# A change to a kernel

A Trainium2 kernel in raw Bass. Each change is traced through the code before it is run; then its result is given, and at the end why.

## The inputs

The reference program's inputs, by name, type and shape:

~~~text
x: float32 [16, 256, 128]
ctx_1024: float32 [16, 1601, 128]
L0_attn_Wqk: float32 [128, 256]
L0_attn_bqk: float32 [256]
L0_attn_Wv: float32 [128, 128]
L0_attn_bv: float32 [128]
L0_attn_Wn: float32 [128, 16]
L0_attn_bn: float32 [16]
L0_attn_Wo: float32 [128, 128]
L0_attn_bo: float32 [128]
L0_xattn_Wq: float32 [128, 128]
L0_xattn_Wk: float32 [128, 128]
L0_xattn_Wv: float32 [128, 128]
L0_xattn_Wo: float32 [128, 128]
L0_ffn_wqkv: float32 [2, 128, 1536]
L0_ffn_q_scale: float32 [2, 64]
L0_ffn_k_scale: float32 [2, 64]
L0_ffn_wo: float32 [2, 512, 128]
L0_ffn_ln_g: float32 [2, 128]
L0_ffn_ln_b: float32 [2, 128]
L0_ffn_w1: float32 [2, 128, 682]
L0_ffn_b1: float32 [2, 682]
L0_ffn_w2: float32 [2, 341, 128]
L0_ffn_b2: float32 [2, 128]
~~~

## The kernel

This version passes the check below. Parts that the changes do not touch are left out, as marked.

~~~python
from contextlib import ExitStack
import concourse.bass as bass
from concourse import mybir
from concourse.bass import ds
F32 = mybir.dt.float32
BF16 = mybir.dt.bfloat16
I32 = mybir.dt.int32
ALU = mybir.AluOpType
ACT = mybir.ActivationFunctionType
AX = mybir.AxisListType
P = 128
B, S, D = 16, 256, 128
T = B * S
H, HD = 16, 8
HG, HL = 4, 4
PARTS = 3
COMBOS = PARTS * PARTS
ROWS = COMBOS * HD
PAIR_DMAS = 2 * COMBOS
CTX = 1601
ST = (CTX + P - 1) // P
CTXP = ST * P
KCH = CTXP // HG
VCH = [(0, 4), (4, 7), (7, 10), (10, 13)]
CH = 512
NCH = T // CH
FH, FD = 8, 64
# ... lines 28 to 33 left out
class Own:
    def __init__(self, eng, sem, per):
        self.eng, self.sem, self.per, self.base, self.n = eng, sem, per, 0, 0
    def turn(self, i):
        assert self.n in (0, self.per), (self.n, self.per)
        self.base, self.n = i * self.per, 0
# ... lines 40 to 43 left out
    def wait(self, n=None):
        self.eng.wait_ge(self.sem, self.base + (self.n if n is None else n))
def layer_norm(nc, tag, norms, src, dst, loads=(), zeros=(), gain=None, source=None,
# ... lines 47 to 51 left out
    with ExitStack() as ctx:
        sb = lambda name, shape, dt: ctx.enter_context(nc.sbuf_tensor(f"{tag}_{name}", shape, dt))
        ps = lambda name, shape: ctx.enter_context(nc.psum_tensor(f"{tag}_{name}", shape, F32))
        sem = lambda name: ctx.enter_context(nc.semaphore(f"{tag}_{name}"))
# ... lines 56 to 62 left out
        at = [slice(n * CH, (n + 1) * CH) for n in range(NCH)]
# ... lines 64 to 67 left out
        block = ctx.enter_context(nc.Block())
        if loads or source is not None:
            @block.sync
            def _(sp):
                if source is not None:
                    for n in range(NCH):
                        sp.dma_start(src[:, at[n]], source[:, at[n]]).then_inc(arrived[n], 16)
                for tile, dram in loads:
                    sp.dma_start(tile, dram).then_inc(landed, 16)
                if loads:
                    sp.wait_ge(landed, 16 * len(loads))
        if zeros:
            @block.gpsimd
            def _(pool):
                for n, ap in enumerate(zeros):
                    pool.memset(ap, 0.0).then_inc(cleared, 1)
                    pool.wait_ge(cleared, n + 1)
# ... lines 85 to 126 left out
        def _(dve):
            def refine(g):
                done = (run * NG + g) * 3
# ... lines 130 to 183 left out
def retention_project(nc, zT, w, qp, kp, vtok, q9, k9, packed):
    with ExitStack() as ctx:
        sb = lambda name, shape, dt=F32: ctx.enter_context(nc.sbuf_tensor(f"r_{name}", shape, dt))
        ps = lambda name, shape: ctx.enter_context(nc.psum_tensor(f"r_{name}", shape, F32))
        sem = lambda name: ctx.enter_context(nc.semaphore(f"r_{name}"))
# ... lines 189 to 192 left out
        psq = [ps(f"psq{u}", [P, CH]) for u in range(2)]
        psk = [ps(f"psk{u}", [P, CH]) for u in range(2)]
        psn = [ps(f"psn{u}", [P, CH]) for u in range(2)]
        psv = [ps(f"psv{u}", [P, CH]) for u in range(2)]
        h_ready, projected, neg_bn = sem("h_ready"), sem("projected"), sem("neg_bn")
        n_exp, k_ready, hi_ready, mid_ready = sem("n_exp"), sem("k_ready"), sem("hi_ready"), sem("mid_ready")
        q_ready, v_ready, rest, last = sem("q_ready"), sem("v_ready"), sem("rest"), sem("last")
        nbn = sb("nbn", [P, 1])
        block = ctx.enter_context(nc.Block())
# ... lines 202 to 209 left out
        def _(sp):
            for m in range(2):
                sp.wait_ge(last, 2 * m + 2)
                stack_pair(sp, m, qp, kp, q9[m], k9[m], packed[m])
            for m in range(2):
                sp.wait_ge(packed[m], PAIR_DMAS * 16)
        @block.tensor
        def _(pe):
            def chunk(n, u):
                pe.wait_ge(h_ready, n + 1)
                if not isinstance(n, int):
                    pe.wait_ge(k_ready, n - 1)
                    pe.wait_ge(v_ready, n - 1)
                pe.matmul(psn[u][:, :], w["wn"][:, :], hc[u][:, :], start=True, stop=True)
                pe.matmul(psq[u][:, :], w["wq"][:, :], hc[u][:, :], start=True, stop=True)
                pe.matmul(psk[u][:, :], w["wk"][:, :], hc[u][:, :], start=True, stop=True)
                for t in range(CH // P):
                    ins = pe.matmul(psv[u][:, t * P:(t + 1) * P], hc[u][:, t * P:(t + 1) * P],
                                    w["wv"][:, :], start=True, stop=True)
                ins.then_inc(projected, 1)
            chunks(pe, chunk)
        @block.gpsimd
        def _(pool):
            def chunk(n, u):
                if not isinstance(n, int):
                    pool.wait_ge(projected, n - 1)
                pool.tensor_copy(hc[u][:, :], zT[:, ds(n * CH, CH)]).then_inc(h_ready, 1)
            chunks(pool, chunk)
# ... lines 238 to 257 left out
        def _(dve):
            with dve.Fori(0, NCH // 2) as i:
                for u in range(2):
# ... lines 261 to 263 left out
                    dve.scalar_tensor_tensor(q32[u][:, :], psq[u][:, :], w["bq"][:, 0:1], inv_n[u][:, :],
                                             ALU.add, ALU.mult).then_inc(q_ready, 1)
                    dve.tensor_tensor(vtok[:, ds(n * (CH // P), CH // P), :],
                                      psv[u][:, :].rearrange("p (t n) -> p t n", n=P),
                                      w["bv"][:, :].unsqueeze(1).broadcast_to([P, CH // P, P]),
                                      ALU.add).then_inc(v_ready, 1)
                    for m, (x, parts) in enumerate(((k32[u], kp), (q32[u], qp))):
                        dve.wait_ge(hi_ready, 2 * n + m + 1)
                        dve.tensor_tensor(x[:, :], x[:, :], parts[:, 0, at], ALU.subtract).then_inc(rest, 1)
                    for m, (x, parts) in enumerate(((k32[u], kp), (q32[u], qp))):
                        dve.wait_ge(mid_ready, 2 * n + m + 1)
                        dve.tensor_tensor(parts[:, 2, at], x[:, :], parts[:, 1, at], ALU.subtract).then_inc(last, 1)
def retention(nc, xT, w, qp, kp, vtok, causal, q9, k9, vb, packed):
    with ExitStack() as ctx:
        sb = lambda name, shape, dt=F32: ctx.enter_context(nc.sbuf_tensor(f"a_{name}", shape, dt))
        ps = lambda name, shape: ctx.enter_context(nc.psum_tensor(f"a_{name}", shape, F32))
        sem = lambda name: ctx.enter_context(nc.semaphore(f"a_{name}"))
        m0 = [sb(f"m0{r}", [P, HL, S]) for r in range(2)]
        m1 = [sb(f"m1{r}", [P, HL, P]) for r in range(2)]
        oT = [sb(f"oT{u}", [P, S]) for u in range(2)]
# ... lines 284 to 291 left out
        mixed, o_ready, out_ready, added = sem("mixed"), sem("o_ready"), sem("out_ready"), sem("added")
        block = ctx.enter_context(nc.Block())
# ... lines 294 to 301 left out
        def _(sp):
            with sp.Fori(0, B // 4 - 1) as i:
                for w2 in range(2):
                    sp.wait_ge(score1, (2 * i + w2 + 1) * 2 * HG)
                    stack_pair(sp, 2 * i + w2 + 2, qp, kp, q9[w2], k9[w2], packed[w2])
        @block.gpsimd
        def _(pool):
            def turn(n, w4):
                if not isinstance(n, int) or n >= 2:
                    pool.wait_ge(mixed, (n - 1) * HG)
                for g in range(HG):
                    lo = g * HL * HD
                    ins = pool.tensor_copy(vb[w4 % 2][:, :, g, :, HD * g:HD * (g + 1)],
                                           vtok[:, ds(2 * n, 2), lo:lo + HL * HD].rearrange("p t (h d) -> p t h d", h=HL))
                ins.then_inc(v_ready, 1)
            turns(pool, turn)
        @block.tensor
        def _(pe):
            def project_out(n, u):
                pe.wait_ge(o_ready, n + 1)
                pe.matmul(psy[:, 0:S], w["wo"][:, :], oT[u][:, :], start=True, stop=True).then_inc(out_ready, 1)
            def turn(n, w4):
# ... lines 324 to 336 left out
                def mix(g):
                    c = n * HG + g
                    if g == 0:
                        pe.wait_ge(v_ready, n + 1)
                    pe.wait_ge(masked0, c + 1)
                    pe.wait_ge(copied, c + 1)
                    for h in range(HL):
                        pe.matmul(pso[32 * h:32 * h + 32, u * S:(u + 1) * S], vb[u][:, 0, g, h, :], m0[g % 2][:, h, :],
                                  start=(g == 0), stop=False)
                    pe.wait_ge(masked1, c + 1)
                    for h in range(HL):
                        ins = pe.matmul(pso[32 * h:32 * h + 32, u * S + P:(u + 1) * S], vb[u][:, 1, g, h, :],
                                        m1[g % 2][:, h, :], start=False, stop=(g == HG - 1))
                    ins.then_inc(mixed, 1)
# ... lines 351 to 364 left out
        def _(dve):
            def add(n):
                dve.wait_ge(out_ready, n + 1)
                at = ds(n * S, S)
                dve.scalar_tensor_tensor(xT[:, at], psy[:, 0:S], w["bo"][:, 0:1], xT[:, at],
                                         ALU.add, ALU.add).then_inc(added, 1)
            def turn(n, w4):
                for g in range(HG):
                    c = n * HG + g
                    dve.wait_ge(score0, c + 1)
                    dve.tensor_tensor(m0[g % 2][:, :, 0:P], ps0[g % 2][:, :, :], diagonal,
                                      ALU.mult).then_inc(masked0, 1)
                    dve.wait_ge(score1, c + 1)
                    dve.tensor_tensor(m1[g % 2][:, :, :], ps1[g % 2][:, :, :], diagonal,
                                      ALU.mult).then_inc(masked1, 1)
                    if g == 1 and (not isinstance(n, int) or n > 0):
                        add(n - 1)
            turns(dve, turn)
            add(B - 1)
        @block.scalar
        def _(act):
            def turn(n, w4):
                u = w4 % 2
                for g in range(HG):
                    c = n * HG + g
                    act.wait_ge(score_full, c + 1)
                    act.activation(m0[g % 2][:, :, P:S], ps_full[g % 2][:, :, :], ACT.Copy).then_inc(copied, 1)
# ... lines 392 to 660 stand in the diff
    UNIT = [(0, (0, 1, 2, 3)), (0, (4, 5, 6, 7)), (1, (0, 1)), (1, (2, 3)), (1, (4, 5)), (1, (6, 7))]
    KEYS = [(0, P), (WINDOW, S)]
    NEWTON = 12
    QK = 2 * FH
    with ExitStack() as ctx:
        sb = lambda name, shape, dt=F32: ctx.enter_context(nc.sbuf_tensor(f"{tag}_{name}", shape, dt))
        ps = lambda name, shape: ctx.enter_context(nc.psum_tensor(f"{tag}_{name}", shape, F32))
        sem = lambda name: ctx.enter_context(nc.semaphore(f"{tag}_{name}"))
        hs, qz, prob = cleared
        tabA, tabB = sb("tabA", [P, 2, 2, FD]), sb("tabB", [P, 2, 2, FD])
# ... lines 671 to 682 left out
        oT = sb("oT", [P, FH // 2, S])
# ... lines 684 to 687 left out
        pss = [ps(f"pss{r}", [P, CH]) for r in range(2)]
        pso = ps("pso", [P, FH // 2, S])
        ready, shifted, qk_projected, squared = sem("ready"), sem("shifted"), sem("qk_projected"), sem("squared")
        v_projected, v_ready, summed, raw_ready = sem("v_projected"), sem("v_ready"), sem("summed"), sem("raw_ready")
        straight, halved = sem("straight"), sem("halved")
        joined, newton, scaled = sem("joined"), sem("newton"), [sem(f"scaled{t}") for t in range(2)]
        flipped, placed, scored, masked = sem("flipped"), sem("placed"), sem("scored"), sem("masked")
        negated, exped, inverted, normed = sem("negated"), sem("exped"), sem("inverted"), sem("normed")
        turned, copied, valued, o_ready = sem("turned"), sem("copied"), sem("valued"), sem("o_ready")
        placed_k, out_ready, added = sem("placed_k"), sem("out_ready"), sem("added")
        block = ctx.enter_context(nc.Block())
        def exists(n):
            return not isinstance(n, int) or 0 <= n < B
        def at_least(eng, sem, value):
            if not isinstance(value, int) or value > 0:
                eng.wait_ge(sem, value)
# ... lines 704 to 728 left out
        def _(pool):
# ... lines 730 to 736 left out
            def join(n, u, t):
                if exists(n):
                    pool.wait_ge(halved, (2 * n + t) * 2 + 2)
                    pool.wait_ge(straight, 2 * n + t + 1)
                    pool.tensor_tensor(direct[u][t][:, :, :], direct[u][t][:, :, :], turned_half[t][:, :, :],
                                       ALU.add).then_inc(joined, 1)
# ... lines 743 to 749 left out
            def turn(n, u):
                for s in range(NSU):
                    if s == 3:
                        turn_halves(n + 2, 0)
                        join(n + 2, u, 0)
                        turn_halves(n + 2, 1)
                    if s == 4:
                        join(n + 2, u, 1)
                        scale_keys(n + 2, u, 0)
                        scale_keys(n + 2, u, 1)
            pool.wait_ge(ready, 2)
            turns(pool, turn)
        @block.tensor
        def _(pe):
# ... lines 764 to 775 left out
            def project_v(n, u, t):
                if exists(n):
# ... lines 778 to 781 left out
                    pe.matmul(psvy[:, :], hs[u][:, t * P:(t + 1) * P], w["wqkv"][:, 2 * INNER:3 * INNER],
                              start=True, stop=True).then_inc(v_projected, 1)
# ... lines 784 to 794 left out
            def score(n, u, s):
                if exists(n):
                    blk, heads = UNIT[s]
                    nh, lo, hi = keys_of(s)
                    if s == 0:
                        pe.wait_ge(placed, 4 * n + 4)
                        pe.wait_ge(placed_k, 2 * n + 2)
                    at_least(pe, masked, n * NSU + s - 1)
                    for m, h in enumerate(heads):
                        ins = pe.matmul(scores_of(pss[s % 2], s)[:, m, :], qz[u][:, h, blk * P:(blk + 1) * P],
                                        kT[u][:, h // 2, lo:hi], start=True, stop=True)
                    ins.then_inc(scored, 1)
# ... lines 807 to 835 left out
            def turn(n, u):
# ... lines 837 to 856 left out
        def _(dve):
# ... lines 858 to 926 left out
            def add(n):
# ... lines 928 to 931 left out
            def turn(n, u):
# ... lines 933 to 965 left out
        def _(act):
# ... lines 967 to 980 left out
            def place(n, u, t):
# ... lines 982 to 986 left out
                for e in range(2):
                    rows = slice(64 * e, 64 * e + 64)
# ... lines 989 to 1008 left out
            def turn(n, u):
# ... lines 1010 to 1029 left out
def gated_unit(nc, tag, zT, hs, w, xT=None, out=None):
    with ExitStack() as ctx:
        sb = lambda name, shape, dt=F32: ctx.enter_context(nc.sbuf_tensor(f"{tag}_{name}", shape, dt))
        ps = lambda name, shape: ctx.enter_context(nc.psum_tensor(f"{tag}_{name}", shape, F32))
        sem = lambda name: ctx.enter_context(nc.semaphore(f"{tag}_{name}"))
# ... lines 1035 to 1040 left out
        down, added = sem("down"), sem("added")
        summed, stored = (sem("summed"), sem("stored")) if out is not None else (None, None)
        block = ctx.enter_context(nc.Block())
        if out is not None:
            @block.sync
            def _(sp):
                for n in range(NCH):
                    sp.wait_ge(summed, n + 1)
                    sp.dma_start(out[:, n * CH:(n + 1) * CH], xT[:, n * CH:(n + 1) * CH]).then_inc(stored, 16)
                sp.wait_ge(stored, 16 * NCH)
# ... lines 1051 to 1057 left out
        def _(pe):
# ... lines 1059 to 1067 left out
            def narrow(n, u):
                pe.wait_ge(gate_ready, HC * (n + 1))
                if not isinstance(n, int) or n > 0:
                    pe.wait_ge(added, n)
# ... lines 1072 to 1084 left out
        def _(act):
            with act.Fori(0, NCH) as n:
                for c in range(HC):
                    act.wait_ge(up, HC * n + c + 1)
                    act.activation(gelu[c][:, :], psg[c][:, :], ACT.Gelu,
                                   bias=w["b1"][:, HC + c:HC + c + 1]).then_inc(gelu_ready, 1)
        @block.vector
        def _(dve):
            def add(n):
                dve.wait_ge(down, n + 1)
                at = ds(n * CH, CH)
                dve.scalar_tensor_tensor(zT[:, at], psy[:, :], w["b2"][:, 0:1], zT[:, at],
                                         ALU.add, ALU.add).then_inc(added, 1)
                if out is not None:
                    dve.wait_ge(added, n + 1)
                    dve.tensor_tensor(xT[:, at], xT[:, at], zT[:, at], ALU.add).then_inc(summed, 1)
            def shift_by_bias(n):
                at = ds(n * CH, CH)
                dve.tensor_scalar(hs[:, at], hs[:, at], w["ln_b"][:, 0:1], None, ALU.add).then_inc(affine, 1)
            def chunk(n, u):
                for c in range(HC):
                    dve.wait_ge(gelu_ready, HC * n + c + 1)
                    dve.scalar_tensor_tensor(gated[u][c][:, :], psa[c][:, :], w["b1"][:, c:c + 1], gelu[c][:, :],
                                             ALU.add, ALU.mult).then_inc(gate_ready, 1)
# ... lines 1109 to 1115 left out
def build(nc, a, out):
    with ExitStack() as ctx:
        sb = lambda name, shape, dt=F32: ctx.enter_context(nc.sbuf_tensor(name, shape, dt))
        xT = sb("xT", [P, T])
        zT = sb("zT", [P, T])
# ... lines 1121 to 1123 left out
        norms = {"ones_mean": ones_mean, "eps": eps, "pick": pick, "runs": 0, "sems": [
            ctx.enter_context(nc.semaphore(f"norm_{n}")) for n in (
                "mean_ready", "centered", "square_ready", "var_ready", "log_ready", "guess_ready", "newton",
                "spread", "normed")]}
        made = ctx.enter_context(nc.semaphore("made"))
        with nc.Block() as block:
            @block.vector
            def _(dve):
                dve.memset(pick[:, :], 0.0).then_inc(made, 1)
                dve.wait_ge(made, 1)
                for c in range(4):
                    dve.memset(pick[32 * c:32 * c + 1, :], 1.0).then_inc(made, 1)
                dve.memset(ones_mean[:, :], 1.0 / D)
                dve.memset(eps[:, :], 1e-5).then_inc(made, 1)
                dve.wait_ge(made, 6)
        with ExitStack() as c1:
            w, loads = tiles_for(nc, c1, "w1", {
# ... lines 1141 to 1144 left out
            s1 = lambda name, shape, dt=F32: c1.enter_context(nc.sbuf_tensor(name, shape, dt))
            q9, k9 = ([s1(f"{x}9{m}", [P, H, 2 * S], BF16) for m in range(2)] for x in "qk")
            vb = [s1(f"vb{u}", [P, 2, HG, HL, 32]) for u in range(2)]
            layer_norm(nc, "n1", norms, xT, zT, loads,
                       [x[64:P, :, :].bitcast(F32) for x in (*q9, *k9)] + [x[:, :, :, :, :] for x in vb],
                       source=a["x"])
            qp, kp = s1("qp", [P, PARTS, T], BF16), s1("kp", [P, PARTS, T], BF16)
            vtok = s1("vtok", [P, T // P, D])
            packed = [c1.enter_context(nc.semaphore(f"packed{m}")) for m in range(2)]
            retention_project(nc, zT, w, qp, kp, vtok, q9, k9, packed)
            retention(nc, xT, w, qp, kp, vtok, w["causal"], q9, k9, vb, packed)
        with ExitStack() as c2:
            w, loads = tiles_for(nc, c2, "w2", {
# ... lines 1158 to 1174 stand in the diff
                w, more = tiles_for(nc, c3, f"w3{l}", {
                    "wqkv": (a["f_wqkv"][l], [P, 3 * INNER]), "wo": (a["f_wo"][l], [P, FH // 2, D]),
                    "cosine": (a["cosine"], [P, 2, 2, FD]), "sine": (a["sine"], [P, 2, 2, FD]),
                    "scales": (a["f_scales"][l], [P, 2, FD]), "scales_turned": (a["f_scales_turned"][l], [P, 2, FD]),
                    "window": (a["window"], [P, 2, S]), "identity": (a["identity"], [P, P]),
                    "ln_g": (a["f_ln_g"][l], [P, 1]), "ln_b": (a["f_ln_b"][l], [P, 1]),
                    "w1": (a["f_w1"][l], [P, 2 * HC * P]), "b1": (a["f_b1"][l], [P, 2 * HC]),
                    "w2": (a["f_w2"][l], [P, HC, D]), "b2": (a["f_b2"][l], [P, 1])})
                ws.append(w)
                loads += more
# ... lines 1185 to 1197 left out
                    gated_unit(nc, f"g{l}", zT, hs, w, xT, out)
def tiles_for(nc, ctx, tag, table):
    tiles = {k: ctx.enter_context(nc.sbuf_tensor(f"{tag}_{k}", shape, F32)) for k, (_, shape) in table.items()}
    return tiles, [(tiles[k][tuple(slice(None) for _ in shape)], dram) for k, (dram, shape) in table.items()]
def layouts(x, ctx_1024, L0_attn_Wqk, L0_attn_bqk, L0_attn_Wv, L0_attn_bv, L0_attn_Wn, L0_attn_bn, L0_attn_Wo,
            L0_attn_bo, L0_xattn_Wq, L0_xattn_Wk, L0_xattn_Wv, L0_xattn_Wo, L0_ffn_wqkv, L0_ffn_q_scale,
            L0_ffn_k_scale, L0_ffn_wo, L0_ffn_ln_g, L0_ffn_ln_b, L0_ffn_w1, L0_ffn_b1, L0_ffn_w2, L0_ffn_b2):
    import numpy as np
    f = lambda v: np.ascontiguousarray(np.asarray(v), dtype=np.float32)
    col = lambda v: f(v).reshape(-1, 1)
# ... lines 1208 to 1214 stand in the diff
    hmaj = np.array([h for d in range(HD) for h in range(H)])
    wqk, bqk = np.asarray(L0_attn_Wqk), np.asarray(L0_attn_bqk)
    def spread(wo):
        return f(np.asarray(wo).reshape(HG, HL, HD, D).transpose(1, 0, 2, 3).reshape(H * HD, D))
    w1 = np.zeros((DEPTH, D, 2, HC * P), np.float32)
    w1[..., 0:HID] = np.asarray(L0_ffn_w1).reshape(DEPTH, D, 2, HID)
    b1 = np.zeros((DEPTH, 2, HC * P), np.float32)
    b1[..., 0:HID] = np.asarray(L0_ffn_b1).reshape(DEPTH, 2, HID)
    w2 = np.zeros((DEPTH, HC * P, D), np.float32)
    w2[:, 0:HID] = np.asarray(L0_ffn_w2)
    qk_scales = np.stack([np.asarray(L0_ffn_q_scale), np.asarray(L0_ffn_k_scale)], 1)
    both = lambda g: f(np.broadcast_to(g(qk_scales)[:, None], (DEPTH, P, 2, FD)))
    half = np.arange(0, FD, 2, dtype=np.float32)
# ... lines 1228 to 1234 left out
    sine = np.stack([-by_scale(sin), by_scale(sin)], 2)
    tiles = lambda v: f(v.reshape(2, P, 2, FD).transpose(1, 0, 2, 3))
    cosine, sine = tiles(cosine), tiles(sine)
    window = np.full((P, 2, S), NEG, np.float32)
    for blk in range(2):
        i = blk * P + s
        window[:, blk][(t <= i) & (t >= i - WINDOW)] = 0.0
    return {
        "x": f(np.asarray(x).reshape(T, D).T),
        "r_wq": f(wqk[:, 0:D][:, dmaj]), "r_wk": f(wqk[:, D:][:, dmaj]), "r_wn": f(np.asarray(L0_attn_Wn)[:, hmaj]),
# ... lines 1245 to 1251 stand in the diff
        "f_scales": both(lambda v: v), "f_scales_turned": both(lambda v: np.roll(v, FD // 2, axis=-1)),
        "f_ln_g": f(L0_ffn_ln_g)[:, :, None], "f_ln_b": f(L0_ffn_ln_b)[:, :, None],
        "f_w1": w1.reshape(DEPTH, D, 2 * HC * P), "f_b1": f(b1.reshape(DEPTH, 2 * HC, P).transpose(0, 2, 1)),
        "f_w2": f(w2.reshape(DEPTH, HC, P, D).transpose(0, 2, 1, 3)), "f_b2": f(L0_ffn_b2)[:, :, None],
        "cosine": cosine, "sine": sine, "window": window, "identity": np.eye(P, dtype=np.float32),
        "causal": (s <= t).astype(np.float32),
    }
def kernel(**inputs):
    import numpy as _np
    import concourse.bacc as _bacc
# ... lines 1262 to 1272 left out
~~~

## The check

Each version is built for the chip and then run in the instruction-level simulator with its race detector on. The run must end, and the outputs must be finite and agree with the reference within bounds. A version can fail by a data race, a semaphore race, a deadlock, NaN or inf, wrong values, a read of memory that it has not written, or a refusal by the build. The simulator fills memory that was never written with NaN and refuses most reads of bytes that still belong to an earlier tile.

## Change 1, to the kernel above

~~~diff
--- before.py
+++ after.py
@@ -392,269 +392,236 @@
                 act.wait_ge(mixed, (n + 1) * HG)
                 act.activation(oT[u][:, :], pso[:, u * S:(u + 1) * S], ACT.Copy).then_inc(o_ready, 1)
             turns(act, turn)
-def stack_half(sp, e, tiles, queries, keys, stacked):
-    for a in range(PARTS):
-        for b in range(PARTS):
-            r = (a * PARTS + b) * HD
-            sp.dma_start(tiles["qx"][e][r:r + HD, :, :], tiles["qp"][64 * e:64 * e + 64, a, queries]).then_inc(stacked, 16)
-            sp.dma_start(tiles["kx"][e][r:r + HD, :, :], tiles["kp"][64 * e:64 * e + 64, b, :]).then_inc(stacked, 16)
-def cross_start(nc, zT, w, tiles):
-    with ExitStack() as ctx:
-        sb = lambda name, shape, dt=F32: ctx.enter_context(nc.sbuf_tensor(f"xq_{name}", shape, dt))
-        ps = lambda name, shape: ctx.enter_context(nc.psum_tensor(f"xq_{name}", shape, F32))
-        sem = lambda name: ctx.enter_context(nc.semaphore(f"xq_{name}"))
-        qp, kp, cT, vnext = tiles["qp"], tiles["kp"], tiles["cT"], tiles["vnext"]
-        rest = [sb(f"rest{u}", [P, CH]) for u in range(4)]
-        psq = [ps(f"psq{u}", [P, CH]) for u in range(4)]
-        psv = [ps(f"psv{c}", [P, CH]) for c in range(4)]
-        projected, hi_ready, rest_ready = sem("projected"), sem("hi_ready"), sem("rest_ready")
-        mid_ready, lo_ready, stacked = sem("mid_ready"), sem("lo_ready"), sem("stacked")
-        v_projected, v_copied = sem("v_projected"), sem("v_copied")
-        block = ctx.enter_context(nc.Block())
-        def groups(eng, body):
-            body(0, KCH, kp, lambda u: slice(u * KCH, (u + 1) * KCH))
-            with eng.Fori(1, NCH // 4 + 1) as i:
-                body(i, CH, qp, lambda u: ds((4 * (i - 1) + u) * CH, CH))
-        @block.sync
-        def _(sp):
-            kx, qx = tiles["kx"][0], tiles["qx"][0]
-            for b, ready in enumerate((hi_ready, mid_ready, lo_ready)):
-                sp.wait_ge(ready, 4)
-                for a in range(PARTS):
-                    r = (a * PARTS + b) * HD
-                    sp.dma_start(kx[r:r + HD, :, :], kp[0:64, b, :]).then_inc(stacked, 16)
-            for a, ready in enumerate((hi_ready, mid_ready, lo_ready)):
-                sp.wait_ge(ready, 5)
-                for b in range(PARTS):
-                    r = (a * PARTS + b) * HD
-                    sp.dma_start(qx[r:r + HD, :, :], qp[0:64, a, 0:S]).then_inc(stacked, 16)
-            sp.wait_ge(stacked, 2 * COMBOS * 16)
-        @block.tensor
-        def _(pe):
-            for c in range(4):
-                pe.matmul(psq[c][:, 0:KCH], w["wk"][:, :], cT[:, c * KCH:(c + 1) * KCH],
-                          start=True, stop=True).then_inc(projected, 1)
-            with pe.Fori(1, NCH // 4 + 1) as i:
-                for u in range(4):
-                    pe.wait_ge(rest_ready, 4 * (i - 1) + u + 1)
-                    pe.matmul(psq[u][:, :], w["wq"][:, :], zT[:, ds((4 * (i - 1) + u) * CH, CH)],
-                              start=True, stop=True).then_inc(projected, 1)
-            for c, (a, b) in enumerate(VCH):
-                for j in range(a, b):
-                    ins = pe.matmul(psv[c][:, (j - a) * P:(j - a + 1) * P], cT[:, j * P:(j + 1) * P],
-                                    w["wv"][:, :], start=True, stop=True)
-                ins.then_inc(v_projected, 1)
-        @block.scalar
-        def _(act):
-            def group(i, width, parts, at):
-                for u in range(4):
-                    act.wait_ge(projected, 4 * i + u + 1)
-                    act.activation(parts[:, 0, at(u)], psq[u][:, 0:width], ACT.Copy).then_inc(hi_ready, 1)
-                for u in range(4):
-                    act.wait_ge(rest_ready, 4 * i + u + 1)
-                    act.activation(parts[:, 1, at(u)], rest[u][:, 0:width], ACT.Copy).then_inc(mid_ready, 1)
-            groups(act, group)
-            for c, (a, b) in enumerate(VCH):
-                act.wait_ge(v_projected, c + 1)
-                act.activation(vnext[:, a:b, :], psv[c][:, 0:(b - a) * P].rearrange("p (t n) -> p t n", n=P),
-                               ACT.Copy).then_inc(v_copied, 1)
-        @block.vector
-        def _(dve):
-            def group(i, width, parts, at):
-                for u in range(4):
-                    dve.wait_ge(hi_ready, 4 * i + u + 1)
-                    if not isinstance(i, int):
-                        dve.wait_ge(lo_ready, 4 * (i - 1) + u + 1)
-                    dve.tensor_tensor(rest[u][:, 0:width], psq[u][:, 0:width], parts[:, 0, at(u)],
-                                      ALU.subtract).then_inc(rest_ready, 1)
-                for u in range(4):
-                    dve.wait_ge(mid_ready, 4 * i + u + 1)
-                    dve.tensor_tensor(parts[:, 2, at(u)], rest[u][:, 0:width], parts[:, 1, at(u)],
-                                      ALU.subtract).then_inc(lo_ready, 1)
-            groups(dve, group)
-def cross_attention(nc, xT, w, tiles, context):
+def cross_attention(nc, zT, xT, w, tiles, context):
+    PAIRS = HG * ST // 2
     UNITS = HG * ST
-    NSTACK = 2 * COMBOS * 16
-    K_AT = {9: 0, 16: 1, 22: 2, 29: 3}
-    V_AT = {32: 0, 35: 1, 42: 2, 45: 3}
-    WO_AT = 3
-    NP = 4
+    PACKED = 2 * PARTS * HL * 16
+    SLOT = [p % 3 for p in range(18)] + [0, 1, 2, 3, 0, 1, 2, 3]
+    O_AT, K_AT, Q_AT, V_AT = 2, {4: 0, 6: 1, 8: 2, 10: 3}, 12, {14: 0, 16: 1, 18: 2, 20: 3}
+    assert len(SLOT) == PAIRS
     with ExitStack() as ctx:
         sb = lambda name, shape, dt=F32: ctx.enter_context(nc.sbuf_tensor(f"x_{name}", shape, dt))
         ps = lambda name, shape: ctx.enter_context(nc.psum_tensor(f"x_{name}", shape, F32))
         sem = lambda name: ctx.enter_context(nc.semaphore(f"x_{name}"))
-        cT, kx, qx, kp, vnext = (tiles[k] for k in ("cT", "kx", "qx", "kp", "vnext"))
-        krest = sb("krest", [P, KCH])
-        v = tiles["v"]
-        probs = [sb(f"probs{r}", [P, HL, S]) for r in range(NP)]
+        cT, v = tiles["cT"], tiles["v"]
+        kp, krest = sb("kp", [P, PARTS, CTXP], BF16), sb("krest", [P, KCH])
+        qp, qrest = sb("qp", [P, PARTS, S], BF16), sb("qrest", [P, S])
+        kx = [sb(f"kx{u}", [P, HG, CTXP], BF16) for u in range(2)]
+        qx = [sb(f"qx{u}", [P, HG, PARTS * S], BF16) for u in range(2)]
+        vnext = sb("vnext", [P, ST, D])
+        probs = [[sb(f"probs{s}{y}", [P, 2, 2, S]) for y in range(2)] for s in range(4)]
         oT = sb("oT", [P, S])
-        pss = [ps(f"pss{r}", [P, HL, S]) for r in range(2)]
-        acc = [ps(f"acc{r}", [P, CH]) for r in range(2)]
-        psk = ps("psk", [P, CH])
-        psv = ps("psv", [P, CH])
-        c_landed, stacked = sem("c_landed"), [sem(f"stacked{e}") for e in range(2)]
-        k_projected, k_cut, v_projected, v_copied, v_set = (
-            sem("k_projected"), sem("k_cut"), sem("v_projected"), sem("v_copied"), sem("v_set"))
+        pss = [ps(f"pss{b}", [P, 2, 2, S]) for b in range(3)]
+        acc = ps("acc", [P, CH])
+        psp = ps("psp", [P, CH])
+        c_landed = [sem(f"c_landed{u}") for u in range(2)]
+        stacked = [sem(f"stacked{u}") for u in range(2)]
+        projected, freed = sem("projected"), sem("freed")
+        k_cut, q_cut, v_set, v_copied = sem("k_cut"), sem("q_cut"), sem("v_set"), sem("v_copied")
         scored, weighed, mixed, o_ready = sem("scored"), sem("weighed"), sem("mixed"), sem("o_ready")
-        out_ready, added = sem("out_ready"), sem("added")
         block = ctx.enter_context(nc.Block())
+        def o_use(n):
+            return 10 * n + 18 if not isinstance(n, int) or n < B - 1 else 10 * n + 9
+        def k_use(m, c):
+            return 10 * m - 1 + c if not isinstance(m, int) or m else c
+        def q_use(m):
+            return 10 * m + 3 if not isinstance(m, int) or m else 4
+        def v_use(m, c):
+            return 10 * m + 4 + c if not isinstance(m, int) or m else 5 + c
         def turns(eng, body):
-            body(0, 0)
+            body(0, 0, 0)
             with eng.Fori(0, B // 2 - 1) as i:
-                body(2 * i + 1, 1)
-                body(2 * i + 2, 0)
-            body(B - 1, 1, last=True)
+                body(2 * i + 1, 1, i)
+                body(2 * i + 2, 0, i + 1)
+            body(B - 1, 1, B // 2 - 1, last=True)
         @block.sync
         def _(sp):
-            def load(n):
-                sp.dma_start(cT[:, :], context[ds(n, 1), :, :].rearrange("a p s -> (a p) s")).then_inc(c_landed, 16)
-            def stack(n, e):
-                stack_half(sp, e, tiles, ds(n * S, S), slice(0, CTXP), stacked[e])
-            def turn(n, par, last=False):
-                if not (isinstance(n, int) and n == 0):
-                    sp.wait_ge(scored, n * UNITS)
-                stack(n, 1)
-                if not last:
-                    sp.wait_ge(k_cut, (n + 1) * 4 * HG)
-                    stack(n + 1, 0)
-                    if not (isinstance(n, int) and n == B - 2):
-                        sp.wait_ge(v_projected, (n + 1) * HG)
-                        load(n + 2)
-            load(1)
-            turn(0, 0)
-            with sp.Fori(1, B - 2) as i:
-                turn(i, None)
-            turn(B - 2, 0)
-            turn(B - 1, 1, last=True)
+            def load(m, par):
+                sp.dma_start(cT[par][:, :], context[m, :, :]).then_inc(c_landed[par], 16)
+            def stack(m, par):
+                sp.wait_ge(k_cut, 3 * HG * (m + 1))
+                for r in range(HL):
+                    for b in range(PARTS):
+                        to = 32 * r + HD * b
+                        sp.dma_start(kx[par][to:to + HD, :, :], kp[32 * r:32 * r + 32, b, :]).then_inc(stacked[par], 16)
+                sp.wait_ge(q_cut, 3 * (m + 1))
+                for r in range(HL):
+                    for b in range(PARTS):
+                        to = 32 * r + HD * b
+                        sp.dma_start(qx[par][to:to + HD, :, :],
+                                     qp[32 * r:32 * r + 32, :, :].rearrange("p a l -> p (a l)")).then_inc(stacked[par], 16)
+            def turn(n, par):
+                sp.wait_ge(scored, n * PAIRS + 1)
+                stack(n + 1, 1 - par)
+                if n + 3 < B:
+                    sp.wait_ge(projected, v_use(n + 1, 3) + 1)
+                    load(n + 3, 1 - par)
+            load(1, 1)
+            stack(0, 0)
+            sp.wait_ge(projected, v_use(0, 3) + 1)
+            load(2, 0)
+            for n in range(B - 1):
+                turn(n, n % 2)
+            sp.wait_ge(stacked[1], B // 2 * PACKED)
         @block.tensor
         def _(pe):
-            def project_keys(m, c):
-                pe.wait_ge(c_landed, m * 16)
-                if not (isinstance(m, int) and m == 1 and c == 0):
-                    pe.wait_ge(k_cut, ((m - 1) * HG + c) * 4 - 2)
-                pe.matmul(psk[:, 0:KCH], w["wk"][:, :], cT[:, c * KCH:(c + 1) * KCH],
-                          start=True, stop=True).then_inc(k_projected, 1)
-            def project_values(m, c):
-                if not (isinstance(m, int) and m == 1 and c == 0):
-                    pe.wait_ge(v_copied, (m - 1) * HG + c)
-                if c == 0 and not (isinstance(m, int) and m < 2):
-                    pe.wait_ge(added, m - 1)
+            def begin(use):
+                if not (isinstance(use, int) and use == 0):
+                    pe.wait_ge(freed, use)
+            def project_keys(m, par, half, c):
+                if c == 0 and not (isinstance(m, int) and m == 0):
+                    pe.wait_ge(c_landed[par], (half + 1) * 16)
+                begin(k_use(m, c))
+                pe.matmul(psp[:, 0:KCH], w["wk"][:, :], cT[par][:, c * KCH:(c + 1) * KCH],
+                          start=True, stop=True).then_inc(projected, 1)
+            def project_queries(m):
+                begin(q_use(m))
+                pe.matmul(psp[:, 0:S], w["wq"][:, :], zT[:, ds(m * S, S)], start=True, stop=True).then_inc(projected, 1)
+            def project_values(m, par, c):
+                begin(v_use(m, c))
                 for j in range(*VCH[c]):
-                    ins = pe.matmul(psv[:, (j - VCH[c][0]) * P:(j - VCH[c][0] + 1) * P], cT[:, j * P:(j + 1) * P],
+                    ins = pe.matmul(psp[:, (j - VCH[c][0]) * P:(j - VCH[c][0] + 1) * P], cT[par][:, j * P:(j + 1) * P],
                                     w["wv"][:, :], start=True, stop=True)
-                ins.then_inc(v_projected, 1)
-            def score(n, u):
-                g, j = u // ST, u % ST
-                if u % (UNITS // 2) == 0:
-                    wanted = (n + g // 2) * NSTACK
-                    if not (isinstance(n, int) and n == 0 and g == 0):
-                        pe.wait_ge(stacked[g // 2], wanted)
-                if not (isinstance(n, int) and n == 0 and u < 2):
-                    pe.wait_ge(weighed, n * UNITS + u - 1)
-                for h in range(HL):
-                    hh = (g % 2) * HL + h
-                    ins = pe.matmul(pss[u % 2][:, h, :], kx[g // 2][:, hh, j * P:(j + 1) * P], qx[g // 2][:, hh, :],
-                                    start=True, stop=True)
-                ins.then_inc(scored, 1)
-            def mix(n, par, u):
-                g, j = u // ST, u % ST
-                if j == 0:
-                    pe.wait_ge(v_set, n * HG + g + 1)
-                if u == 0 and not (isinstance(n, int) and n < 2):
-                    pe.wait_ge(o_ready, n - 1)
-                pe.wait_ge(weighed, n * UNITS + u + 1)
-                for h in range(HL):
-                    ins = pe.matmul(acc[par][32 * h:32 * h + 32, 0:S], v[:, j, g, h, :],
-                                    probs[u % NP][:, h, :], start=(u == 0), stop=(u == UNITS - 1))
-                ins.then_inc(mixed, 1)
+                ins.then_inc(projected, 1)
             def project_out(n):
                 pe.wait_ge(o_ready, n + 1)
-                pe.matmul(psv[:, 0:S], w["wo"][:, :], oT[:, :], start=True, stop=True).then_inc(out_ready, 1)
-            def turn(n, par, last=False):
+                begin(o_use(n))
+                pe.matmul(psp[:, 0:S], w["wo"][:, :], oT[:, :], start=True, stop=True).then_inc(projected, 1)
+            def score(n, par, half, p):
+                if p == 0:
+                    pe.wait_ge(stacked[par], (half + 1) * PACKED)
+                if not (isinstance(n, int) and n == 0 and p < 1):
+                    pe.wait_ge(weighed, n * UNITS + (0, 1)[p] if p < 2 else n * UNITS + 2 * p - 1)
+                for e in range(2):
+                    g, j = divmod(2 * p + e, ST)
+                    for a in range(PARTS):
+                        for r in range(HL):
+                            rows = slice(32 * r, 32 * r + PARTS * HD)
+                            ins = pe.matmul(pss[(2 * p + r // 2) % 3][:, r % 2, e, :], kx[par][rows, g, j * P:(j + 1) * P],
+                                            qx[par][rows, g, a * S:(a + 1) * S], start=(a == 0), stop=(a == PARTS - 1))
+                ins.then_inc(scored, 1)
+            def mix(n, p):
+                if p == 0 and not (isinstance(n, int) and n == 0):
+                    pe.wait_ge(o_ready, n)
+                pe.wait_ge(weighed, n * UNITS + 2 * p + 2)
+                for e in range(2):
+                    u = 2 * p + e
+                    g, j = divmod(u, ST)
+                    if j == 0:
+                        pe.wait_ge(v_set, n * HG + g + 1)
+                    for r in range(HL):
+                        ins = pe.matmul(acc[32 * r:32 * r + 32, 0:S], v[:, j, g, r, :],
+                                        probs[SLOT[p]][r // 2][:, r % 2, e, :], start=(u == 0), stop=(u == UNITS - 1))
+                ins.then_inc(mixed, 1)
+            def turn(n, par, half, last=False):
                 first = isinstance(n, int) and n == 0
-                for u in range(UNITS):
-                    if u + 2 < UNITS:
-                        score(n, u + 2)
-                    elif not last:
-                        score(n + 1, u + 2 - UNITS)
-                    mix(n, par, u)
-                    if u == WO_AT and not first:
+                for p in range(PAIRS):
+                    if p == 0 and not first:
+                        mix(n - 1, PAIRS - 1)
+                    if p + 1 < PAIRS:
+                        score(n, par, half, p + 1)
+                    if p == O_AT and not first:
                         project_out(n - 1)
-                    if u in K_AT and not last:
-                        project_keys(n + 1, K_AT[u])
-                    if u in V_AT and not last:
-                        project_values(n + 1, V_AT[u])
-            score(0, 0)
-            score(0, 1)
+                    if p in K_AT and not last:
+                        project_keys(n + 1, 1 - par, half, K_AT[p])
+                    if p == Q_AT and not last:
+                        project_queries(n + 1)
+                    if p in V_AT and not last:
+                        project_values(n + 1, 1 - par, V_AT[p])
+                    if p > 0:
+                        mix(n, p - 1)
+                    if p + 1 == PAIRS and not last:
+                        score(n + 1, 1 - par, half + par, 0)
+            for c in range(HG):
+                project_keys(0, 0, 0, c)
+            project_queries(0)
+            for c in range(HG):
+                project_values(0, 0, c)
+            score(0, 0, 0, 0)
             turns(pe, turn)
+            mix(B - 1, PAIRS - 1)
             project_out(B - 1)
         @block.scalar
         def _(act):
-            def turn(n, par, last=False):
-                for u in range(UNITS):
-                    act.wait_ge(scored, n * UNITS + u + 1)
-                    if not (isinstance(n, int) and n == 0 and u < NP):
-                        act.wait_ge(mixed, n * UNITS + u - NP + 1)
-                    act.activation(probs[u % NP][:, :, :], pss[u % 2][:, :, :], ACT.Sigmoid,
-                                   scale=HD ** -0.5).then_inc(weighed, 1)
+            def turn(n, par, half, last=False):
+                first = isinstance(n, int) and n == 0
+                for p in range(PAIRS):
+                    before = max((q for q in range(p) if SLOT[q] == SLOT[p]), default=None)
+                    if before is None:
+                        before = max(q for q in range(PAIRS) if SLOT[q] == SLOT[p]) - PAIRS
+                    act.wait_ge(scored, n * PAIRS + p + 1)
+                    if not (first and before < 0):
+                        act.wait_ge(mixed, n * PAIRS + before + 1)
+                    for y in range(2):
+                        act.activation(probs[SLOT[p]][y][:, :, :, :], pss[(2 * p + y) % 3][:, :, :, :], ACT.Sigmoid,
+                                       scale=HD ** -0.5).then_inc(weighed, 1)
             turns(act, turn)
         @block.vector
         def _(dve):
             def cut_keys(m, c):
                 at = slice(c * KCH, (c + 1) * KCH)
-                done = ((m - 1) * HG + c) * 4
-                dve.wait_ge(k_projected, (m - 1) * HG + c + 1)
-                dve.tensor_copy(kp[:, 0, at], psk[:, 0:KCH]).then_inc(k_cut, 1)
+                use, done = k_use(m, c), (m * HG + c) * 3
+                dve.wait_ge(projected, use + 1)
+                dve.tensor_copy(kp[:, 0, at], psp[:, 0:KCH]).then_inc(k_cut, 1)
                 dve.wait_ge(k_cut, done + 1)
-                dve.tensor_tensor(krest[:, :], psk[:, 0:KCH], kp[:, 0, at], ALU.subtract).then_inc(k_cut, 1)
+                dve.tensor_tensor(krest[:, :], psp[:, 0:KCH], kp[:, 0, at], ALU.subtract).then_inc(freed, 1)
+                dve.wait_ge(freed, use + 1)
+                dve.tensor_copy(kp[:, 1, at], krest[:, :]).then_inc(k_cut, 1)
                 dve.wait_ge(k_cut, done + 2)
-                dve.tensor_copy(kp[:, 1, at], krest[:, :]).then_inc(k_cut, 1)
-                dve.wait_ge(k_cut, done + 3)
                 dve.tensor_tensor(kp[:, 2, at], krest[:, :], kp[:, 1, at], ALU.subtract).then_inc(k_cut, 1)
+            def cut_queries(m):
+                use, done = q_use(m), m * 3
+                dve.wait_ge(projected, use + 1)
+                dve.tensor_copy(qp[:, 0, :], psp[:, 0:S]).then_inc(q_cut, 1)
+                dve.wait_ge(q_cut, done + 1)
+                dve.tensor_tensor(qrest[:, :], psp[:, 0:S], qp[:, 0, :], ALU.subtract).then_inc(freed, 1)
+                dve.wait_ge(freed, use + 1)
+                dve.tensor_copy(qp[:, 1, :], qrest[:, :]).then_inc(q_cut, 1)
+                dve.wait_ge(q_cut, done + 2)
+                dve.tensor_tensor(qp[:, 2, :], qrest[:, :], qp[:, 1, :], ALU.subtract).then_inc(q_cut, 1)
             def copy_values(m, c):
                 a, b = VCH[c]
-                dve.wait_ge(v_projected, (m - 1) * HG + c + 1)
+                dve.wait_ge(projected, v_use(m, c) + 1)
                 dve.tensor_copy(vnext[:, a:b, :],
-                                psv[:, 0:(b - a) * P].rearrange("p (t n) -> p t n", n=P)).then_inc(v_copied, 1)
+                                psp[:, 0:(b - a) * P].rearrange("p (t n) -> p t n", n=P)).then_inc(freed, 1)
             def set_values(n, g):
+                dve.wait_ge(freed, v_use(n, 3) + 1)
                 if not (isinstance(n, int) and n == 0):
-                    dve.wait_ge(v_copied, n * HG)
-                    dve.wait_ge(mixed, (n - 1) * UNITS + (g + 1) * ST)
+                    dve.wait_ge(mixed, (n - 1) * PAIRS + ((g + 1) * ST + 1) // 2)
                 lo = g * HL * HD
                 dve.tensor_copy(v[:, :, g, :, HD * g:HD * (g + 1)],
                                 vnext[:, :, lo:lo + HL * HD].rearrange("p j (h d) -> p j h d", h=HL)).then_inc(v_set, 1)
-            def take_out(n, par):
-                dve.wait_ge(mixed, (n + 1) * UNITS)
-                dve.tensor_copy(oT[:, :], acc[par][:, 0:S]).then_inc(o_ready, 1)
+            def take_out(n):
+                dve.wait_ge(mixed, (n + 1) * PAIRS)
+                dve.tensor_copy(oT[:, :], acc[:, 0:S]).then_inc(o_ready, 1)
             def add(n):
-                dve.wait_ge(out_ready, n + 1)
+                dve.wait_ge(projected, o_use(n) + 1)
                 at = ds(n * S, S)
-                dve.tensor_tensor(xT[:, at], psv[:, 0:S], xT[:, at], ALU.add).then_inc(added, 1)
-            def turn(n, par, last=False):
+                dve.tensor_tensor(xT[:, at], psp[:, 0:S], xT[:, at], ALU.add).then_inc(freed, 1)
+            def turn(n, par, half, last=False):
                 first = isinstance(n, int) and n == 0
                 if not first:
-                    take_out(n - 1, 1 - par)
-                for g in range(1, HG):
-                    set_values(n, g)
-                if not first:
+                    take_out(n - 1)
+                    set_values(n, 3)
                     add(n - 1)
                 if not last:
-                    dve.wait_ge(stacked[1], (n + 1) * NSTACK)
-                    cut_keys(n + 1, 0)
-                if not last:
-                    cut_keys(n + 1, 1)
-                    cut_keys(n + 1, 2)
-                if not last:
-                    cut_keys(n + 1, 3)
-                    copy_values(n + 1, 0)
-                    copy_values(n + 1, 1)
-                if not last:
-                    copy_values(n + 1, 2)
-                    copy_values(n + 1, 3)
-                    set_values(n + 1, 0)
-            set_values(0, 0)
+                    dve.wait_ge(stacked[par], (half + 1) * PACKED)
+                    for c in range(HG):
+                        cut_keys(n + 1, c)
+                    cut_queries(n + 1)
+                    for c in range(HG):
+                        copy_values(n + 1, c)
+                    for g in range(HG - 1):
+                        set_values(n + 1, g)
+            for c in range(HG):
+                cut_keys(0, c)
+            cut_queries(0)
+            for c in range(HG):
+                copy_values(0, c)
+            for g in range(HG):
+                set_values(0, g)
             turns(dve, turn)
-            take_out(B - 1, 1)
+            take_out(B - 1)
             add(B - 1)
 def local_attention(nc, tag, zT, w, cleared):
     NSU = 6
@@ -1158,17 +1125,10 @@
                 "wq": (a["x_wq"], [P, D]), "wk": (a["x_wk"], [P, D]), "wv": (a["x_wv"], [P, D]),
                 "wo": (a["x_wo"], [P, D])})
             s2 = lambda name, shape, dt=F32: c2.enter_context(nc.sbuf_tensor(f"x_{name}", shape, dt))
-            tiles = {"cT": s2("cT", [P, CTXP]), "qp": s2("qp", [P, PARTS, T], BF16),
-                     "kp": s2("kp", [P, PARTS, CTXP], BF16), "vnext": s2("vnext", [P, ST, D]),
-                     "v": s2("v", [P, ST, HG, HL, 32]),
-                     "kx": [s2(f"kx{e}", [P, H // 2, CTXP], BF16) for e in range(2)],
-                     "qx": [s2(f"qx{e}", [P, H // 2, S], BF16) for e in range(2)]}
-            loads.append((tiles["cT"][:, :], a["context"][0, :, :]))
-            layer_norm(nc, "n2", norms, xT, zT, loads,
-                       [x[64:P, :, :].bitcast(F32) for x in (*tiles["qx"], *tiles["kx"])]
-                       + [tiles["v"][:, :, :, :, :]])
-            cross_start(nc, zT, w, tiles)
-            cross_attention(nc, xT, w, tiles, a["context"])
+            tiles = {"cT": [s2(f"cT{u}", [P, CTXP]) for u in range(2)], "v": s2("v", [P, ST, HG, HL, 32])}
+            loads.append((tiles["cT"][0][:, :], a["context"][0, :, :]))
+            layer_norm(nc, "n2", norms, xT, zT, loads, [tiles["v"][:, :, :, :, :]])
+            cross_attention(nc, zT, xT, w, tiles, a["context"])
         with ExitStack() as c3:
             ws, loads = [], []
             for l in range(DEPTH):
@@ -1208,7 +1168,7 @@
     rep = lambda v: f(np.broadcast_to(np.asarray(v), (P, np.asarray(v).shape[-1])))
     s = np.arange(P)[:, None]
     t = np.arange(S)[None, :]
-    halves = np.array([(e * 8 + h) * HD + d for e in range(2) for d in range(HD) for h in range(8)])
+    rows = np.array([(HL * g + r) * HD + d for r in range(HL) for d in range(HD) for g in range(HG)])
     context = np.zeros((B, D, CTXP), np.float32)
     context[:, :, 0:CTX] = np.asarray(ctx_1024).transpose(0, 2, 1)
     dmaj = np.array([h * HD + d for d in range(HD) for h in range(H)])
@@ -1245,7 +1205,7 @@
         "r_wv": f(L0_attn_Wv), "r_bq": col(bqk[0:D][dmaj]), "r_bk": col(bqk[D:][dmaj]),
         "r_bn": col(np.asarray(L0_attn_bn)[hmaj]), "r_bv": rep(L0_attn_bv), "r_wo": spread(L0_attn_Wo),
         "r_bo": col(L0_attn_bo),
-        "x_wq": f(np.asarray(L0_xattn_Wq).T[:, halves]), "x_wk": f(np.asarray(L0_xattn_Wk).T[:, halves]),
+        "x_wq": f(np.asarray(L0_xattn_Wq).T[:, rows]), "x_wk": f(np.asarray(L0_xattn_Wk).T[:, rows]),
         "x_wv": f(np.asarray(L0_xattn_Wv).T), "x_wo": spread(np.asarray(L0_xattn_Wo).T),
         "context": context,
         "f_wqkv": f(L0_ffn_wqkv), "f_wo": f(np.asarray(L0_ffn_wo).reshape(DEPTH, FH // 2, P, D).transpose(0, 2, 1, 3)),
~~~

### Trace

1. Hunks in order.
- Functions: `stack_half` and `cross_start` go, and `cross_attention` is rewritten. PSUM is now `pss` (three two-bank tensors), `acc` and a shared `psp`. SBUF gains double `kx`, `qx`, `cT`, plus `kp`, `qp`, `krest`, `qrest`, `vnext` and eight `probs`. Semaphores are `projected`, `freed`, `stacked[2]`, `c_landed[2]`, `k_cut`, `q_cut`, `v_set`, `scored`, `weighed`, `mixed`, `o_ready`; `v_copied` is made and unused.
- `build`: only `cT` and `v` come from outside, and only `v` is zeroed.
- `layouts`: `halves` becomes `rows`, which also reorders `x_wq` and `x_wk`.

2. Space. PAIRS = 26, UNITS = 52, CTXP = 1664, KCH = 416. The body takes kp 9984, krest 1664, qp 1536, qrest 1024, kx 26624, qx 12288, vnext 6656, probs 32768, oT 1024: 93568 bytes. Adding cT 13312, v 26624, xT and zT 32768 and about 2 KiB of weights gives roughly 168000, far under 208 KiB. PSUM is 3·4096 + 2·2048 = 16384, exactly eight banks; 416 columns fit one bank.

3. Layout. `rows` puts head HL*g+r, dim d at partition 32r + 4d + g. The DMA from `kp[32 * r:32 * r + 32, b, :]` (32×1664) to `kx[par][to:to + HD, :, :]` (8×4×1664) walks d outer, g inner on both sides, so kx[32r+8b+d, g] is part b. The qx DMA matches at 32 rows of 768 against 8×4×768, replicated for three b. Later destination dims stay within one partition. The score sums rows b,d over three a, which gives all nine products. The output row 32r + 8g + d agrees with `spread`, which orders rows r, g, d.

4. Is unwritten kx read, now that its memset is gone? The slice is `slice(32 * r, 32 * r + PARTS * HD)`, 24 rows, and b = 0..2 writes exactly those. Rows 24 to 31 of each quadrant are never touched. Padded keys come from zero context: their sigmoid is 0.5, but their v is 0.

5. Do row tiles share a bank? r=0,1 write the two banks of pss[2p%3]; r=2,3 write the two of pss[(2p+1)%3]. Each row tile has its own bank inside a pair, which the Trainium skill's PSUM page requires of different row tiles. Pair p+1 reuses buffer 2p%3 for r=2,3, but only after a `weighed` wait, hence after the earlier writes completed. Start partitions 0, 32, 64, 96 are the legal row positions. Within a bank, e=0 finishes a=0..2 before e=1 starts; that start clears bits and leaves the e=0 data.

6. Are the score waits large enough? Activation 2p+y reads buffer (2p+y)%3. For p ≥ 2 the latest earlier reader is index 2p-2, so 2p-1 completions are needed, as written. For p=1, buffer 0 was read by index 0: one. For p=0 of the next n, buffer 0 was read by index 51 (51%3=0): n·52, as written. `scored` sits on the last matmul, and matmuls complete in order.

7. Probability slots. p=3 waits for mix 0; p=18..20 wait for 15..17; p=22 for 18; p=25 for 21; p=21 for the previous 25 (n·26). p=0 uses 22-26=-4, so mixed ≥ n·26-3, which is the previous mix 22. On the first turn only negative ones are skipped. Mix waits for 2p+2 activations, covering both y.

8. The shared `psp`. Uses: m=0 has keys 0–3, query 4, values 5–8. Turn 0 gives m=1: 9–12, 13, 14–17. Turn 1 has out(0)=18, then 19–22, 23, 24–27, and out(1)=28. At the end m=15 takes 149–157, out(14)=158, out(15)=10·15+9=159. The issue order at p=2, 4..10, 12, 14..20 matches. Each use raises `projected` and `freed` once, and VectorE takes them in the same order, so `freed >= use` proves the bank was read.

9. Key cutting. Done counts go 0,3,…: copy →+1, subtract raises `freed`, copy →+2, subtract →+3. The waits done+1, `freed` use+1 and done+2 cover each read-after-write. The next chunk's write of krest follows its wait for done+4 overall, past the earlier readers. Queries do the same with q_cut.

10. Does stacking meet a rewrite? PACKED = 384 is 24 DMAs of 16. VectorE waits for stacked[par] ≥ (half+1)·384 before cutting n+1, so kp and qp are fully read. SP waits for `scored` ≥ 26n+1 before writing kx[1-par], so all scores of n-1 are finished. Score(2) is called with half+par = 0+1, hence 768 on stacked[0]. m=15 needs 8·384, and eight odd stacks exist. stack(n+2) cannot be issued before stack(n) landed, since the cut of n+1 lies between; no foreign increment meets a wait.

11. Context loads. m=1: c_landed[1] ≥ 16; m=2: [0] ≥ 16 (load 0 used the norm block's own semaphore); m=3: [1] ≥ 32; m=14: 112 for seven loads; m=15: 128 for eight. load(n+3) follows the last value projection of n+1, the last reader of that cT.

12. Values. Groups end in pairs 6, 12, 19, 25, so counts 7, 13, 20, 26 equal ((g+1)·13+1)//2. v_set counts run 4, then 5,6,7, then 8 from group 3 at the next turn. set_values reads vnext after `freed` v_use(n,3)+1. The next copy overwrites vnext behind set_values(n,3) on the same strict FIFO queue; add(n-1) and every cut, with their waits, lie between.

13. Can it lock? In turn n PE issues mix(n-1,25), score(n,1), then mix(n,0) waiting for o_ready ≥ n. VectorE reaches take_out(n-1) after set_values(n,2), which needs 20 mixes of n-1, all issued in the previous turn. project_out then needs freed ≥ 10(n-1)+18 = 10n+8, value copies already made. add feeds key use 10n+9 at p=4. score(n+1,0) at p=25 needs the stack whose cuts fed p=4..12. Mix 19 needs group 3, set at the turn's start. No cycle appears.

14. oT is rewritten by take_out(n) after add(n-1) waited for project_out(n-1). acc restarts after o_ready n. Every VectorE instruction has one PSUM input.

15. Nothing found fails. The riskiest access is the reuse of a pss buffer by other row tiles; `pe.wait_ge(weighed, ...)` closes it. Left-out lines might still use a removed name, which the print cannot show. The forecast is a pass.

Verdict before the run: it passes the check (chance of passing: 86 in 100).

### Result

The version passed the check. It also gave the right result on a Trainium2 chip.

## Why change 1 passed

A near version failed with a data race:

~~~text
RaceCondition: Single-core race (core 0)
READ(x_cT0) without proper synchronization with prior op WRITE(x_cT0) that updates x_c_landed0 to 16, but this READ only waited on x_c_landed0 >= 0. The prior op is SDMA packets on HWDGE queue of SP (qSPDynamicHW) engines 0,1,2,3,4,5,6,7,8,9,10,11,12,13,14,15 (#193 on engine 0).
Prior Instruction I-2427 :  SP DMACopy wait:S[x_projected]>=9 out=[dt.float32@x_cT0_set:[[1664, 128], [1, 1664]]] in=[dt.float32@in_context_set+425984:[[1664, 128], [1, 1664]]] queue=qSPDynamicHW mode=Copy oob_is_err=True cce_op=AluOpType.bypass single_packet=False ant_dge_precooked=True  update:S[x_c_landed0]+=16
[cut]
~~~

From that version to this one (the hunks that bear on the fault; 3 others are left out):

~~~diff
--- before.py
+++ after.py
@@ -476,5 +471,5 @@
             def project_keys(m, par, half, c):
                 if c == 0 and not (isinstance(m, int) and m == 0):
-                    pe.wait_ge(c_landed[par], (half + 1 - (1 - par)) * 16 if par == 0 else (half + 1) * 16)
+                    pe.wait_ge(c_landed[par], (half + 1) * 16)
                 begin(k_use(m, c))
                 pe.matmul(psp[:, 0:KCH], w["wk"][:, :], cT[par][:, c * KCH:(c + 1) * KCH],
~~~

The place that could most easily have broken is the context double buffer: PE must not read `cT[0]` before the load issued for that turn has landed. The closing line is `pe.wait_ge(c_landed[par], (half + 1) * 16)`.

Context 0 arrives through the `loads` list, whose semaphore is `landed`, so the first DMA on `c_landed[0]` is `load(2, 0)`. Turn 1 calls `project_keys(2, 0, 0, c)` with `half` 0, and the line demands 16. For m = 14 `half` is 6 and the demand is 112, against seven even loads. For m = 15 it is 128, against eight odd loads.

The near version computed `(half + 1 - (1 - par)) * 16` for `par == 0`, which is 0 at that call, so the wait held nothing. Its message says this: a READ of `x_cT0` waited only on `x_c_landed0 >= 0`. The write is I-2427, with `x_projected>=9` (`v_use(0, 3) + 1`) and source offset 425984 = 2·128·1664, which is `load(2, 0)`. The message does not print the reading instruction; likely it is the m = 2 key projection.

The rule, that the full 16 must have arrived before data counts as landed, is on the Trainium skill's DMA page; the shortfall is in the code and the message.

The trace in hindsight. The forecast was right. Step 11 decided it: it recounted m=2 to 16, m=3 to 32, m=14 to 112 and m=15 to 128, and noted that load 0 used another semaphore. The near version's even demands were one load too small.

Step 14 is false in "Every VectorE instruction has one PSUM input": the copies from `krest` and `qrest`, the last subtractions and `set_values` have none; the true bound is at most one.

Step 13 leaves out `score(n, 2)`, which PE issues between score(n,1) and mix(n,0), and step 8 lists out(1)=28 under turn 1, though PE issues it in turn 2; neither changes a count. The other recounted numbers stand. The run settles step 15's doubt about removed names in left-out lines, since the version built; step 15 named the `pss` reuse as riskiest, and that waiting (steps 5 and 6) holds too.

To carry over. When a buffer is doubled and its first load arrives on another semaphore, list for each parity which load is the first on that semaphore and evaluate the wait at the first use, checking that it never demands 0.
